# A change to a kernel

A Trainium2 kernel in raw Bass. Each change is traced through the code before it is run; then its result is given, and at the end why.

## The inputs

From the reference program:

~~~python
kernel_name = 'mk_seq_preln_d1_jaxref_r8_788ef5'
~~~

The reference program's inputs, by name, type and shape:

~~~text
L0_attn_x: float32 [16, 256, 256]
L0_attn_wq: float32 [256, 256]
L0_attn_wk: float32 [256, 256]
L0_attn_wv: float32 [256, 256]
L0_attn_wo: float32 [256, 256]
L0_ffn_gate_cp: float32 [2033]
L0_ffn_up_cp: float32 [2033]
L0_ffn_down_cp: float32 [2033]
~~~

## The kernel

This version passes the check below. Parts that the changes do not touch are left out, as marked.

~~~python
from contextlib import ExitStack
import numpy as np
import concourse.bass as bass
from concourse import mybir
F32 = mybir.dt.float32
F32R = mybir.dt.float32r
BF16 = mybir.dt.bfloat16
ALU = mybir.AluOpType
ACT = mybir.ActivationFunctionType
AX = mybir.AxisListType
B, S, D = 16, 256, 256
H, DH = 16, 16
INTER = 1024
WINDOW = 32
AHEAD = WINDOW // 2
EPS = 1e-5
SCALE = DH ** -0.5
NEG = -1e30
SEQS = 2
T = SEQS * S
TURNS = B // SEQS
TT = T // 128
KB = D // 128
IB = INTER // 128
NP = H // 2
NG = H // 4
J1 = 128 - AHEAD
W1 = S - J1
STACK = 64
MROW = 3 * DH
COMPRESSION = 128.9
NW = INTER * D
NC = max(16, int(NW / COMPRESSION))
NI = NC - 1
def spline_grid():
    t = np.linspace(0.0, NC - 1.0, NW, dtype=np.float64)
    i = np.clip(np.floor(t).astype(np.int64), 0, NC - 2)
    f = (t - i).astype(np.float32)
    first = np.searchsorted(i, np.arange(NI))
    return i, f, first, np.append(first[1:], NW) - first
GRID_I, GRID_F, FIRST, COUNT = spline_grid()
LEN = int(COUNT.min())
GI = -(-NI // 128)
assert COUNT.max() == LEN + 1
def fraction_table():
    table = np.zeros((GI * 128, LEN + 1), np.float32)
    for i in range(NI):
        table[i, :COUNT[i]] = GRID_F[FIRST[i]:FIRST[i] + COUNT[i]]
    return np.ascontiguousarray(table.reshape(GI, 128, LEN + 1).transpose(1, 0, 2)).reshape(128, -1)
def spline_runs():
    runs, i = [], 0
    while i < NI:
        n = 1
        while i + n < NI and (i + n) % 128 and FIRST[i + n] - FIRST[i] == LEN * n:
            n += 1
        runs.append((i, n))
        i += n
    return runs
N_S = SEQS * NP * 2
N_G = SEQS * NG
S1_AHEAD = 5
NORM = [("ln1a", 0), ("ln1b", 0), ("ln1a", 1), ("ln1b", 1)]
FRONT = ([("zt", 0), ("zt", 1)]
         + [("qk", i) for i in range(4)] + [("load", s) for s in range(SEQS)]
         + [("s1", i) for i in range(2 * S1_AHEAD)])
LATE = [("ot", 2), ("ot", 3), ("on", 1), ("ln2b", 0), ("xr", 1), ("wo", 2), ("wo", 3), ("z2", 0),
        ("ln2a", 1), ("ln2b", 1), ("z2", 1)]
def order(back, front, norm, early=()):
    early = dict(early)
    def chosen(*steps):
        out = []
        for name in " ".join(steps).split():
            what = name.rstrip("0123456789")
            step = (what.rstrip("_"), int(name[len(what):]))
            if step in LATE or step[0] in ("gua", "gu", "ic", "dna", "dn"):
                there = back
            elif step[0] in ("x", "ln1a", "ln1b"):
                there = norm
            elif step[0] in ("zt", "qk", "load") or (step[0] == "s1" and step[1] < 2 * S1_AHEAD):
                there = front
            else:
                there = True
            out += ([step] if there else []) + early.get(step, [])
        return out
    def pair(k):
        return f"s1_{2 * k} s1_{2 * k + 1}"
    steps = chosen("xr1 ot2 v0", pair(5), "ot3 v1 ln2b0", pair(6), "on1 v2 v3 zt0 wo2 wo3 zt1", pair(7),
                   "qk0 ln2a1 mt0 qk1 ln2b1 z2_0 qk2 z2_1 qk3 x0")
    steps += chosen("gua0 gu0 gua1 gu1 gua2 gu2 ic0 gua3 gu3 gua4 gu4 ic1 gua5 gu5")
    fill = ["gua6 ic2", "gu6", "gua7", "gu7", "gua8 ic3", "gu8", "gua9 gu9", "av0", "gua10 ic4", "gu10", "gua11 gu11",
            "av1", "gua12 ic5", "gu12", "gua13 gu13", "av2"]
    for h in range(NP):
        steps += chosen(f"sc{h}", fill[2 * h], pair(NP + h), fill[2 * h + 1])
    steps += chosen("mt1 load0 gua14 gu14 ic6 av3 gua15 gu15 ic7")
    fill = ["dna0", "ln1a0", "dna1", "ot0 ln1a1", "dn0 ln1b0", "ot1 ln1b1", "dn1", "av4", "dna2", "on0", "dn2", "av5 xr0", "dna3", "dn3",
            "av6", ""]
    for h in range(NP, 2 * NP):
        steps += chosen(f"sc{h}", fill[2 * (h - NP)])
        if h >= 2 * NP - S1_AHEAD:
            steps += chosen(pair(h - 2 * NP + S1_AHEAD))
        steps += chosen(fill[2 * (h - NP) + 1])
    steps += chosen("load1 wo0 av7 wo1 ln2a0")
    return steps + early.get("end", [])
BACK_ONLY = (LATE + [(what, i) for ib in range(IB)
                     for what, i in (("gua", 2 * ib), ("gu", 2 * ib), ("gua", 2 * ib + 1), ("gu", 2 * ib + 1), ("ic", ib))]
             + [(what, j) for j in range(TT) for what in ("dna", "dn")])
def at(turn, each, n):
    t, off = turn
    return t * each + (off * each + n + 1)
def build(nc, x, wqk, wv, wo, points, fractions, ident, identb, upper, out):
    ctx = ExitStack()
    with ctx:
        def sb(name, shape, dt=F32):
            return ctx.enter_context(nc.sbuf_tensor(name, shape, dt))
        def sem(name):
            return ctx.enter_context(nc.semaphore(name))
        qk_scratch = nc.dram_tensor("qk_scratch", (2, SEQS, 2, 2, DH, NP, S), F32, kind="Internal").ap()
        w_scratch = nc.dram_tensor("w_scratch", (3, NW), F32, kind="Internal").ap()
        ID = sb("ID", [128, 128])
        IDB = sb("IDB", [128, 128], BF16)
        UP = sb("UP", [128, 128], BF16)
        WQKh = sb("WQKh", [128, KB, 2 * D], F32R)
        WQKl = sb("WQKl", [128, KB, 2 * D], F32R)
        WV = sb("WV", [128, KB, 2 * D], F32R)
        WO = sb("WO", [128, KB, 2 * D], F32R)
        WGUh = sb("WGUh", [128, 2, KB, INTER], F32R)
        WGUl = sb("WGUl", [128, 2, KB, INTER], F32R)
        WD = sb("WD", [128, IB, 2 * D], F32R)
        X = sb("X", [128, TT, D])
        X1 = sb("X1", [128, TT, D])
        Z = sb("Z", [128, TT, D])
        ST, MV, VE, RSTD = ([sb(f"{n}{i}", [128, TT] + w) for i in range(2)]
                            for n, w in (("ST", [6]), ("MV", [2]), ("VE", []), ("RSTD", [])))
        HALF = sb("HALF", [128, SEQS])
        ZT = sb("ZT", [128, 2, KB, T], F32R)
        YT = sb("YT", [128, 2, KB, T], F32R)
        QKE = sb("QKE", [128, 2, T], F32R)
        QM = sb("QM", [128, NP, 2, T], F32R)
        KS = sb("KS", [128, NP, T], F32R)
        V = sb("V", [128, TT, H, 2, DH])
        M = sb("M", [128, SEQS, 2, H])
        P0 = sb("P0", [128, 2, 4, S])
        P1 = sb("P1", [128, 2, 4, W1])
        OT = sb("OT", [128, NG, S])
        R = sb("R", [128, H])
        VC = sb("VC", [128, D])
        MT = VC[0:H, :]
        QK_OUT = [i.rearrange("p j d -> p (j d)").rearrange("p (a t) -> p a t", a=2).bitcast(F32R)
                  for i in (P0[:, 0, :, :], P0[:, 1, :, :], QKE[:, :, :], X[:, :, :])]
        with ExitStack() as early:
            FR = early.enter_context(nc.sbuf_tensor("FR", [128, GI, LEN + 1], F32))
            SW = early.enter_context(nc.sbuf_tensor("SW", [128, 3, GI, LEN + 1], F32))
            CP = early.enter_context(nc.sbuf_tensor("CP", [128, 3, 4, GI], F32))
            CO = early.enter_context(nc.sbuf_tensor("CO", [128, 3, 3, GI], F32))
            CT = early.enter_context(nc.sbuf_tensor("CT", [128, 3, GI], F32))
        WN = SW[:, :, :, :].rearrange("p m g s -> p (m g s)")[:, 0:3 * 2 * INTER].rearrange(
            "p (m c) -> p m c", m=3)
        GU = sb("GU", [128, 2, T])
        IN = sb("IN", [128, IB, 2, T], F32R)
        RAW = P0[:, :, :, :].rearrange("p a b c -> p (a b c)")
        bank = [ctx.enter_context(nc.psum_tensor(f"bank{i}", [128, 512], F32)) for i in range(8)]
        S_BANK = bank[0:2]
        AV_BANK = bank[2]
        TURN_BANK = bank[3]
        LIN_BANK = bank[4:8]
        TURN_KT = TURN_BANK[:].rearrange("p (k t) -> p k t", k=KB)
        const_loaded, raw_loaded, points_loaded, w_stored, wn_loaded = map(sem, (
            "const_loaded", "raw_loaded", "points_loaded", "w_stored", "wn_loaded"))
        x_loaded = sem("x_loaded")
        xr_loaded, m_loaded, y_stored, qm_loaded, ks_loaded, zero_loaded = (
            [sem(f"{n}{s}") for s in range(SEQS)]
            for n in ("xr_loaded", "m_loaded", "y_stored", "qm_loaded", "ks_loaded", "zero_loaded"))
        qk_stored = [sem(f"qk_stored{n}") for n in range(4)]
        filled, raw_high, raw_low, coef_done, affine_done, cubic_done, spline_done, wt_done, wt_high, wt_low = map(
            sem, ("filled", "raw_high", "raw_low", "coef_done", "affine_done", "cubic_done", "spline_done",
                  "wt_done", "wt_high", "wt_low"))
        z_turned, qk_done, v_prod, s1_done, mt_turned, st_done, av_done, o_turned, on_turned, wo_prod = map(sem, (
            "z_turned", "qk_done", "v_prod", "s1_done", "mt_turned", "st_done", "av_done", "o_turned",
            "on_turned", "wo_prod"))
        z2_turned, gu_prod, dn_prod = map(sem, ("z2_turned", "gu_prod", "dn_prod"))
        z_high, qk_high, v_half, exp_done, ot_done, on_high, z2_high, tanh_done, in_high = map(
            sem, ("z_high", "qk_high", "v_half", "exp_done", "ot_done", "on_high", "z2_high",
                  "tanh_done", "in_high"))
        step_done, z_low, qk_split, v_done, max_done, mt_done, o_done, on_low, x1_done, z2_low = map(sem, (
            "step_done", "z_low", "qk_split", "v_done", "max_done", "mt_done", "o_done", "on_low", "x1_done",
            "z2_low"))
        gate_done, up_done, y_done, bn_on = map(sem, ("gate_done", "up_done", "y_done", "bn_on"))
        var_done, rstd_done, rows_done = ([sem(f"{n}{i}") for i in range(2)] for n in ("var", "rstd", "rows"))
        sel_done, in_low, pool_on = map(sem, ("sel_done", "in_low", "pool_on"))
        loop_sems = [x_loaded,
                     z_turned, qk_done, v_prod, s1_done, mt_turned, st_done, av_done, o_turned, on_turned,
                     wo_prod, z2_turned, gu_prod, dn_prod, z_high, qk_high, v_half, exp_done, ot_done, on_high,
                     z2_high, tanh_done, in_high, step_done, z_low, qk_split, v_done,
                     max_done, mt_done, o_done, on_low, x1_done, z2_low, gate_done, up_done, y_done, sel_done,
                     in_low] + var_done + rstd_done + rows_done + xr_loaded + m_loaded + y_stored + qk_stored
        loop_sems += qm_loaded + ks_loaded + zero_loaded
        DMA = 16
        N_QS, N_QM, N_ZERO, N_M = 2 * SEQS * DMA, 4 * DMA, 2 * DMA, 2 * DMA
        runs = spline_runs()
        extra = [int(i) for i in np.nonzero(COUNT == LEN + 1)[0]]
        W_PIECES = [(i, n, 0, LEN) for i, n in runs] + [(i, 1, LEN, 1) for i in extra]
        W_CHUNK = 6
        N_CHUNKS = -(-len(W_PIECES) // W_CHUNK)
        stores = [("ws", i) for i in range(N_CHUNKS)]
        EARLY = {("v", 3): [("sd", 2), ("sb", 2)], ("mt", 0): stores[0:1],
                 ("sc", 1): stores[1:2], ("sc", 3): stores[2:3], ("sc", 5): stores[3:4], ("sc", 6): stores[4:5],
                 ("sc", 8): stores[5:6], ("sc", 9): stores[6:7], ("sc", 10): stores[7:] + [("wl", 0)],
                 "end": [("wt", u) for u in range(12)]}
        LOADS = [("raw", 0)] + NORM
        STARTUP = (FRONT + [("x", 0)] + NORM
                   + [("co", 0), ("sa", 0), ("sa", 1), ("sa", 2), ("sd", 0), ("sb", 0), ("sd", 1), ("sb", 1)])
        FIRST_TURN = order(False, True, True, EARLY)
        MIDDLE_TURN = order(True, True, True)
        LAST_FRONT = order(True, True, False)
        LAST_TURN = order(True, False, False)
        def values(tile, h):
            return V[:, tile, h, :, :].rearrange("p a c -> p (a c)")
        def spline_bank(u):
            b = LIN_BANK[u % 4][:, :]
            return b if u < 8 else b.rearrange("p (a n) -> p a n", a=2)
        def spline_part(u, part):
            if u < 8:
                m, kb, half = u // 4, u // 2 % 2, u % 2
                return (WGUh, WGUl)[part][:, m, kb, half * 512:(half + 1) * 512]
            ib = 2 * (u - 8)
            return WD[:, ib:ib + 2, part * D:(part + 1) * D]
        def seq(buf, part, s):
            return buf[:, part, :, s * S:(s + 1) * S]
        def raw(i, n):
            return RAW[:, i * KB * D:(i + n) * KB * D].rearrange("p (k c) -> p k c", k=KB)
        def run(eng, turn):
            turn(LOADS, None, None, None, (0, 0))
            turn(STARTUP, None, None, (0, 0), (0, 1))
            turn(FIRST_TURN, None, (0, 0), (0, 1), (0, 2))
            with eng.Fori(1, TURNS - 2) as t:
                turn(MIDDLE_TURN, (t, -1), (t, 0), (t, 1), (t, 2))
            turn(LAST_FRONT, (TURNS - 3, 0), (TURNS - 2, 0), (TURNS - 1, 0), None)
            turn(LAST_TURN, (TURNS - 2, 0), (TURNS - 1, 0), None, None)
            turn(BACK_ONLY, (TURNS - 1, 0), None, None, None)
        block = ctx.enter_context(nc.Block())
        @block.sync
        def _(sp):
            def rows_of(dram, turn, s=None):
                t, off = turn
                first, n = (0, T) if s is None else (s * S, S)
                if isinstance(t, int):
                    a = (t + off) * T + first
                    v = dram[a:a + n, :]
                else:
                    v = dram[bass.ds(t * T + (off * T + first), n), :]
                return v.rearrange("(j p) d -> p j d", p=128)
            def turn(steps, b, m, f, g):
                for what, n in steps:
                    c = b if (what, n) in LATE else m
                    if what == "raw":
                        sp.dma_start(X[:], rows_of(x, (0, 0))).then_inc(x_loaded, DMA)
                        for dst, src in ((ID, ident), (IDB, identb), (UP, upper)):
                            sp.dma_start(dst[:], src).then_inc(const_loaded, DMA)
                        for i, k, w in ((0, 2, wqk), (2, 1, wv), (3, 1, wo)):
                            sp.dma_start(raw(i, k), w.rearrange("(k p) c -> p k c", p=128)).then_inc(raw_loaded, DMA)
                        sp.dma_start(CP[:], points.rearrange("p (m k g) -> p m k g", m=3, k=4)).then_inc(points_loaded, DMA)
                        sp.dma_start(FR[:], fractions.rearrange("p (g s) -> p g s", g=GI)).then_inc(points_loaded, DMA)
                    elif what == "x":
                        sp.wait_ge(qk_stored[3], at(g, N_QS, 0))
                        sp.dma_start(X[:], rows_of(x, g)).then_inc(x_loaded, DMA)
                    elif what == "mt":
                        sp.wait_ge(mt_done, at(m, SEQS, n + 1))
                        for a in range(2):
                            r = STACK * a + MROW
                            sp.dma_start(QM[r:r + 1, :, a, n * S:(n + 1) * S].bitcast(F32),
                                         MT[a * NP:(a + 1) * NP, :]).then_inc(m_loaded[n], DMA)
                    elif what == "qk":
                        sp.wait_ge(qk_split, at(f, 4, n + 1))
                        w, half = divmod(n, 2)
                        for s in range(SEQS):
                            for part in range(2):
                                sp.dma_start(qk_scratch[w, s, part, :, :, half * 4:half * 4 + 4, :].rearrange(
                                    "a d p t -> p (a d) t"), QK_OUT[n][:, part, s * S:(s + 1) * S].bitcast(F32)
                                ).then_inc(qk_stored[n], DMA)
                    elif what == "load":
                        if m is not None:
                            sp.wait_ge(st_done, at(m, N_S, (n + 1) * 2 * NP))
                        else:
                            sp.wait_ge(filled, 3)
                        tokens = slice(n * S, (n + 1) * S)
                        for a in range(2):
                            r, z = STACK * a + MROW, STACK * (1 - a)
                            sp.dma_start(QM[r:r + 1, :, a, tokens].bitcast(F32),
                                         QM[z:z + 1, :, a, tokens].bitcast(F32)).then_inc(zero_loaded[n], DMA)
                        if n == 0:
                            for i in range(4):
                                sp.wait_ge(qk_stored[i], at(f, N_QS, N_QS))
                        for a in range(2):
                            r = STACK * a
                            q, k = qk_scratch[0, n, :, a], qk_scratch[1, n, :, a]
                            sp.dma_start(QM[r:r + 2 * DH, :, a, tokens].bitcast(F32), q).then_inc(qm_loaded[n], DMA)
                            sp.dma_start(QM[r + 2 * DH:r + 3 * DH, :, a, tokens].bitcast(F32), q[0]).then_inc(qm_loaded[n], DMA)
                            sp.dma_start(KS[r:r + DH, :, tokens].bitcast(F32), k[0]).then_inc(ks_loaded[n], DMA)
                            sp.dma_start(KS[r + DH:r + 3 * DH, :, tokens].bitcast(F32), k).then_inc(ks_loaded[n], DMA)
                    elif what == "dn" and n % 2:
                        s = n // 2
                        sp.wait_ge(y_done, at(b, TT, n + 1))
                        sp.dma_start(rows_of(out, b, s), X1[:, 2 * s:2 * s + 2, :]).then_inc(y_stored[s], DMA)
                    elif what == "xr":
                        if n == 1:
                            sp.wait_ge(y_stored[n], at(c, DMA, 0))
                        elif b is not None:
                            sp.wait_ge(y_stored[n], at(b, DMA, DMA))
                        sp.dma_start(X1[:, 2 * n:2 * n + 2, :], rows_of(x, c, n)).then_inc(xr_loaded[n], DMA)
                    elif what == "ws":
                        if n == 0:
                            sp.wait_ge(spline_done, 3)
                        for i, k, a, w in W_PIECES[n * W_CHUNK:(n + 1) * W_CHUNK]:
                            column, p = divmod(i, 128)
                            c = int(FIRST[i]) + a
                            sp.dma_start(w_scratch[:, c:c + k * w].rearrange("m (p s) -> p m s", s=w),
                                         SW[p:p + k, :, column, a:a + w], allow_slow_non_contiguous=w == 1).then_inc(w_stored, DMA)
                    elif what == "wl":
                        sp.wait_ge(w_stored, DMA * len(W_PIECES))
                        for i, w in enumerate((D, D, INTER)):
                            sp.dma_start(WN[:, i, :].rearrange("p (o c) -> p o c", c=w),
                                         w_scratch[i, :].rearrange("(o p c) -> p o c", p=128, c=w)).then_inc(wn_loaded, DMA)
            for i in loop_sems:
                sp.sem_inc(i, 1)
            run(sp, turn)
            for s in range(SEQS):
                sp.wait_ge(y_stored[s], 1 + DMA * TURNS)
        @block.gpsimd
        def _(pool):
            nc.gpsimd.memset(HALF[:], -0.5).then_inc(filled, 1)
            nc.gpsimd.memset(QM[:].bitcast(F32), 0.0).then_inc(filled, 1)
            pool.wait_ge(filled, 2)
            nc.gpsimd.memset(KS[32:64, :, :].bitcast(F32), 1.0).then_inc(filled, 1)
            pool.wait_ge(filled, 3)
            nc.gpsimd.memset(KS[96:128, :, :].bitcast(F32), 1.0).then_inc(filled, 1)
            pool.wait_ge(filled, 4)
            nc.gpsimd.memset(V[:, :, :, 1, :], 1.0).then_inc(filled, 1)
            def turn(steps, b, m, f, g):
                for what, n in steps:
                    c = b if (what, n) in LATE else m
                    if what in ("ln1a", "ln2a"):
                        i, own = (0, g) if what == "ln1a" else (1, c)
                        j = slice(2 * n, 2 * n + 2)
                        pool.wait_ge(var_done[i], at(own, SEQS, n + 1))
                        nc.gpsimd.tensor_tensor(RSTD[i][:, j], VE[i][:, j], HALF[:], ALU.pow).then_inc(rstd_done[i], 1)
                    elif what == "sc" and n % 2:
                        k = n // 2 % 2
                        pool.wait_ge(exp_done, at(m, N_S, 2 * (n + 1)))
                        pool.sem_inc(pool_on, 1)
                        nc.gpsimd.affine_select(out=P0[:, k, :, 0:J1], in_=P0[:, k, :, 0:J1], pattern=[[0, 4], [1, J1]],
                                                compare_op=ALU.is_ge, fill=0.0, base=AHEAD,
                                                channel_multiplier=-1).then_inc(sel_done, 1)
                        nc.gpsimd.affine_select(out=P1[:, k, :, 0:128], in_=P1[:, k, :, 0:128], pattern=[[0, 4], [1, 128]],
                                                compare_op=ALU.is_ge, fill=0.0, base=J1 + AHEAD - 128,
                                                channel_multiplier=-1).then_inc(sel_done, 1)
                    elif what == "ic":
                        pool.wait_ge(in_high, at(b, IB, n + 1))
                        nc.gpsimd.tensor_tensor(IN[:, n, 1, :], GU[:, n % 2, :], IN[:, n, 0, :].bitcast(F32),
                                                ALU.subtract).then_inc(in_low, 1)
            run(pool, turn)
        @block.scalar
        def _(act):
            copy = lambda dst, src: nc.scalar.activation(dst, src, ACT.Copy)
            def turn(steps, b, m, f, g):
                for what, n in steps:
                    c = b if (what, n) in LATE else m
                    if what == "raw":
                        act.wait_ge(raw_loaded, 3 * DMA)
                        copy(WQKh[:], raw(0, 2)).then_inc(raw_high, 1)
                        copy(WV[:, :, 0:D], raw(2, 1)).then_inc(raw_high, 1)
                        copy(WO[:, :, 0:D], raw(3, 1)).then_inc(raw_high, 1)
                    elif what == "sa":
                        if n == 0:
                            act.wait_ge(points_loaded, 2 * DMA)
                            act.wait_ge(coef_done, 8)
                        for k in range(GI):
                            i = nc.scalar.activation(SW[:, n, k, :], FR[:, k, :], ACT.Identity,
                                                     bias=CO[:, n, 1, k:k + 1], scale=CO[:, n, 2, k:k + 1])
                        i.then_inc(affine_done, 1)
                    elif what == "sb":
                        act.wait_ge(cubic_done, 2 * n + 2)
                        for k in range(GI):
                            p = CP[:, n, 1, k:k + 1] if n < 2 else CT[:, n, k:k + 1]
                            i = nc.scalar.activation(SW[:, n, k, :], SW[:, n, k, :], ACT.Identity, bias=p,
                                                     scale=0.5 if n < 2 else 0.25)
                        i.then_inc(spline_done, 1)
                    elif what == "wt":
                        act.wait_ge(wt_done, n + 1)
                        copy(spline_part(n, 0), spline_bank(n)).then_inc(wt_high, 1)
                    elif what == "zt":
# ... lines 391 to 393 left out
                        copy(seq(ZT, 0, n), TURN_KT).then_inc(z_high, 1)
                    elif what == "qk":
                        act.wait_ge(qk_done, at(f, 4, n + 1))
                        if n == 2:
# ... lines 398 to 446 left out
        def _(dve):
# ... lines 448 to 451 left out
            def low(dst, src, high):
                return tt(dst, src, high.bitcast(F32), ALU.subtract)
            def turn(steps, b, m, f, g):
                whole = steps is not MIDDLE_TURN
                step = [0]
                def own(i):
                    step[0] += 1
                    i.then_inc(step_done, 1)
                    if whole:
                        dve.wait_ge(step_done, 1 + base[0] + step[0])
                    else:
                        dve.wait_ge(step_done, f[0] * N_STEP + (1 + base[0] - N_STEP + step[0]))
                def coef(i):
                    coefs[0] += 1
                    i.then_inc(coef_done, 1)
                    dve.wait_ge(coef_done, coefs[0])
                def cubic(i):
                    cubics[0] += 1
                    i.then_inc(cubic_done, 1)
                    dve.wait_ge(cubic_done, cubics[0])
                def residual(j, done):
                    own(tt(X1[:, j, :], X1[:, j, :], LIN_BANK[j][:, D:2 * D], ALU.add))
                    tt(X1[:, j, :], X1[:, j, :], LIN_BANK[j][:, 0:D], ALU.add).then_inc(done, 1)
                for what, n in steps:
                    c = b if (what, n) in LATE else m
                    if what == "raw":
                        dve.wait_ge(raw_high, 3)
                        low(WQKl[:], raw(0, 2), WQKh[:]).then_inc(raw_low, 1)
                        low(WV[:, :, D:2 * D], raw(2, 1), WV[:, :, 0:D]).then_inc(raw_low, 1)
                        low(WO[:, :, D:2 * D], raw(3, 1), WO[:, :, 0:D]).then_inc(raw_low, 1)
                    elif what == "co":
                        dve.wait_ge(points_loaded, 2 * DMA)
                        p0, p1, p2, p3 = (CP[:, :, i, :] for i in range(4))
                        a1, a2, a3 = (CO[:, :, i, :] for i in range(3))
                        coef(tt(a1, p2, p0, ALU.subtract))
# ... lines 487 to 492 left out
                        coef(ts(CT[:], p1, 0.5, None, ALU.mult))
                    elif what == "sd":
                        dve.wait_ge(affine_done, n + 1)
                        cubic(tt(SW[:, n], SW[:, n], FR[:], ALU.mult))
                        for k in range(GI):
                            i = stt(out=SW[:, n, k, :], in0=SW[:, n, k, :], scalar=CO[:, n, 0, k:k + 1],
                                    in1=FR[:, k, :], op0=ALU.add, op1=ALU.mult)
                        cubic(i)
                    elif what == "wt":
                        dve.wait_ge(wt_high, n + 1)
                        low(spline_part(n, 1), spline_bank(n), spline_part(n, 0)).then_inc(wt_low, 1)
                    elif what in ("ln1a", "ln2a"):
                        i, src = (0, X) if what == "ln1a" else (1, X1)
                        if what == "ln1a":
                            if n == 0:
                                dve.wait_ge(x_loaded, at(g, DMA, DMA))
                        else:
                            dve.wait_ge(x1_done, at(c, TT, 2 * n + 2))
                        js = (2 * n, 2 * n + 1)
                        for j in js:
# ... lines 513 to 529 left out
                    elif what == "qk":
                        dve.wait_ge(qk_high, at(f, 4, n + 1))
                        low(QK_OUT[n][:, 1, :], LIN_BANK[n][:], QK_OUT[n][:, 0, :]).then_inc(qk_split, 1)
                    elif what == "v":
                        dve.wait_ge(v_half, at(m, TT, n + 1))
# ... lines 535 to 564 left out
                    elif what == "wo":
                        if n % 2 == 0:
                            dve.wait_ge(xr_loaded[n // 2], at(c, DMA, DMA))
                        dve.wait_ge(wo_prod, at(c, TT, n + 1))
                        residual(n, x1_done)
# ... lines 570 to 582 left out
                    elif what == "dn":
                        dve.wait_ge(dn_prod, at(b, TT, n + 1))
                        if n == 0:
                            dve.wait_ge(x1_done, at(b, TT, TT))
                        residual(n, y_done)
                if whole:
# ... lines 589 to 593 left out
            N_STEP = 2 * SEQS + 2 * SEQS + TT + TT + TT
            run(dve, turn)
        @block.tensor
        def _(pe):
            mm = nc.tensor.matmul
            turn_to = nc.tensor.transpose
            def turn_rows(src, s, done):
                for k in range(KB):
                    for it in range(2):
                        i = turn_to(TURN_BANK[:, k * S + it * 128:k * S + (it + 1) * 128],
                                    src[:, 2 * s + it, k * 128:(k + 1) * 128], ID[:])
                i.then_inc(done, 1)
            def columns(b, part, wh, wl, act, done):
                for kb in part:
                    mm(b[:], wh[:, kb], act[:, 0, kb, :], start=kb == 0, stop=False)
                    mm(b[:], wh[:, kb], act[:, 1, kb, :], start=False, stop=False)
                    i = mm(b[:], wl[:, kb], act[:, 0, kb, :], start=False, stop=kb == KB - 1)
                if part[-1] == KB - 1:
                    i.then_inc(done, 1)
            def rows(b, blocks, part, act, w, done=None):
                for k in part:
                    if k < blocks - 1:
                        mm(b[:], act(k, 0), w[:, k, :], start=k == 0, stop=False, skip_group_check=True)
                    mm(b[:, 0:D], act(k, 1), w[:, k, 0:D], start=False, stop=False, skip_group_check=True)
                if part[-1] == blocks - 1:
                    mm(b[:], act(k, 0), w[:, k, :], start=False, stop=True, skip_group_check=True).then_inc(done, 1)
            def turn(steps, b, m, f, g):
                for what, n in steps:
                    c = b if (what, n) in LATE else m
                    if what == "raw":
                        pe.wait_ge(const_loaded, 3 * DMA)
                    elif what == "zt":
                        pe.wait_ge(rows_done[0], at(f, TT, 2 * n + 2))
# ... lines 627 to 633 left out
                    elif what == "qk":
# ... lines 635 to 637 left out
                        if n >= 2 and b is not None:
                            pe.wait_ge(x1_done, at(b, TT, n + 1))
                        elif m is not None and n == 0:
                            pe.wait_ge(v_done, at(m, TT, TT))
                        cols = slice(n * 128, (n + 1) * 128)
                        columns(LIN_BANK[n], range(KB), WQKh[:, :, cols], WQKl[:, :, cols], ZT, qk_done)
                    elif what == "v":
                        if b is None:
                            pe.wait_ge(qk_split, at(m, 4, (n + 2) % 4 + 1))
                        elif n == 0:
                            pe.wait_ge(x1_done, at(b, TT, 2))
                        rows(LIN_BANK[(n + 2) % 4], KB, range(KB), lambda k, part: ZT[:, part, k, n * 128:(n + 1) * 128], WV, v_prod)
                    elif what == "s1":
# ... lines 651 to 658 left out
                        if n < 2 * S1_AHEAD and m is not None:
                            pe.wait_ge(exp_done, at(m, N_S, N_S - 2 * S1_AHEAD + n + 1))
                        elif 2 <= n < 2 * NP:
                            pe.wait_ge(max_done, at(own_turn, N_S, n - 1))
# ... lines 663 to 685 left out
                    elif what == "sc":
# ... lines 687 to 689 left out
                        for jt in range(2):
# ... lines 691 to 694 left out
                            elif f is not None and n > 2 * NP - S1_AHEAD:
                                pe.wait_ge(max_done, at(f, N_S, u - 1 - N_S + 2 * S1_AHEAD))
                            else:
                                pe.wait_ge(exp_done, at(m, N_S, u - 1))
                            mm(S_BANK[jt][:, 0:2 * w], KS[:, p, s * S + jt * 128:s * S + jt * 128 + 128],
                               QM[:, p, :, s * S + (S - w):s * S + S], start=True, stop=True).then_inc(st_done, 1)
                    elif what == "av":
                        if n == 0:
                            pe.wait_ge(filled, 5)
                            pe.wait_ge(v_done, at(m, TT, TT))
                        pe.wait_ge(sel_done, at(m, 2 * N_G, 2 * n + 2))
# ... lines 706 to 727 left out
                    elif what == "wo":
                        if n % 2 == 0:
                            pe.wait_ge(on_low, at(c, SEQS, n // 2 + 1))
                        if n >= 2 and m is not None:
                            pe.wait_ge(v_done, at(m, TT, n - 1))
                        elif n >= 2:
                            pe.wait_ge(y_done, at((c[0] - 1, c[1]), TT, n + 1))
                        elif b is not None:
                            pe.wait_ge(y_done, at(b, TT, n + 1))
                        else:
                            pe.wait_ge(qk_split, at(f, 4, n + 1))
                        rows(LIN_BANK[n], KB, range(KB), lambda k, part: YT[:, part, k, n * 128:(n + 1) * 128], WO, wo_prod)
                    elif what == "z2":
                        pe.wait_ge(rows_done[1], at(c, TT, 2 * n + 2))
                        if n == 0 and m is not None:
                            pe.wait_ge(mt_done, at(m, SEQS, 1))
                        elif n == 0:
                            pe.wait_ge(on_low, at(c, SEQS, SEQS))
                        else:
                            pe.wait_ge(z2_low, at(c, SEQS, 1))
                        turn_rows(Z, n, z2_turned)
                    elif what in ("gua", "gu"):
                        if n == 0:
                            pe.wait_ge(z2_low, at(b, SEQS, SEQS))
                        if what == "gua" and n >= 4:
                            pe.wait_ge((gate_done, up_done)[n % 2], at(b, IB, n // 2 - 1))
                        elif what == "gua" and f is not None:
                            pe.wait_ge(qk_split, at(f, 4, n + 1))
                        elif what == "gua" and n == 0:
                            pe.wait_ge(x1_done, at(b, TT, TT))
                            if m is not None:
                                pe.wait_ge(v_done, at(m, TT, TT))
                        cols = slice(n // 2 * 128, (n // 2 + 1) * 128)
# ... lines 761 to 764 left out
                            pe.wait_ge((gate_done, up_done)[n % 2], at(b, IB, IB - 1 + n // 2))
                        if n == 0:
                            pe.wait_ge(in_low, at(b, IB, IB // 2 if what == "dna" else IB))
                        rows(LIN_BANK[n], IB, range(IB // 2) if what == "dna" else range(IB // 2, IB),
                             lambda k, part: IN[:, k, part, n * 128:(n + 1) * 128], WD, dn_prod)
                    elif what == "wt":
                        if n == 0:
                            pe.wait_ge(wn_loaded, 3 * DMA)
                            pe.wait_ge(qk_split, at(f, 4, 4))
                            pe.wait_ge(x1_done, at(m, TT, 2))
                        elif n >= 4:
                            pe.wait_ge(wt_low, n - 3)
                        for q in range(4):
                            if n < 8:
                                w, kb, ob = n // 4, n // 2 % 2, n % 2 * 4 + q
                                src = WN[:, w, ob * D + kb * 128:ob * D + kb * 128 + 128]
                            else:
                                ib, hb = 2 * (n - 8) + q // 2, q % 2
                                src = WN[:, 2, hb * INTER + ib * 128:hb * INTER + ib * 128 + 128]
                            i = turn_to(LIN_BANK[n % 4][:, q * 128:(q + 1) * 128], src, ID[:])
                        i.then_inc(wt_done, 1)
                        if n == 11:
                            pe.wait_ge(wt_low, 12)
            run(pe, turn)
def kernel(L0_attn_x, L0_attn_wq, L0_attn_wk, L0_attn_wv, L0_attn_wo, L0_ffn_gate_cp, L0_ffn_up_cp,
           L0_ffn_down_cp):
    import ml_dtypes
    import concourse.bacc as bacc
    from concourse.bass_utils import run_bass_kernel_spmd
    def windows(cp):
        cp = np.asarray(cp)
        at = np.clip(np.arange(GI * 128)[None, :] + np.arange(-1, 3)[:, None], 0, NC - 1)
        return cp[at].reshape(4, GI, 128)
    points = np.stack([windows(c) for c in (L0_ffn_gate_cp, L0_ffn_up_cp, L0_ffn_down_cp)])
    arrays = {
        "x": np.asarray(L0_attn_x).reshape(B * S, D),
        "wqk": np.concatenate([np.asarray(L0_attn_wq).T, np.asarray(L0_attn_wk).T], axis=1),
        "wv": np.asarray(L0_attn_wv).T,
        "wo": np.asarray(L0_attn_wo).T,
        "points": points.transpose(3, 0, 1, 2).reshape(128, -1),
        "fractions": fraction_table(),
        "ident": np.eye(128, dtype=np.float32),
        "identb": np.eye(128, dtype=ml_dtypes.bfloat16),
        "upper": (np.triu(np.ones((128, 128)), 1) * NEG).astype(ml_dtypes.bfloat16),
    }
    arrays = {k: np.ascontiguousarray(v) for k, v in arrays.items()}
    nc = bacc.Bacc("TRN2", target_bir_lowering=False, num_devices=1)
    args = [nc.dram_tensor(k, v.shape, mybir.dt.from_np(v.dtype), kind="ExternalInput").ap()
            for k, v in arrays.items()]
    out = nc.dram_tensor("out", (B * S, D), F32, kind="ExternalOutput").ap()
    build(nc, *args, out)
    r = run_bass_kernel_spmd(nc, [arrays], core_ids=[0])
    return r.results[0]["out"].reshape(B, S, D)
~~~

## The check

Each version is built for the chip and then run in the instruction-level simulator with its race detector on. The run must end, and the outputs must be finite and agree with the reference within bounds. A version can fail by a data race, a semaphore race, a deadlock, NaN or inf, wrong values, a read of memory that it has not written, or a refusal by the build. The simulator fills memory that was never written with NaN and refuses most reads of bytes that still belong to an earlier tile.

## Change 1, to the kernel above

~~~diff
--- before.py
+++ after.py
@@ -61,8 +61,7 @@
 S1_AHEAD = 5
 NORM = [("ln1a", 0), ("ln1b", 0), ("ln1a", 1), ("ln1b", 1)]
 FRONT = ([("zt", 0), ("zt", 1)]
-         + [("qk", i) for i in range(4)] + [("load", s) for s in range(SEQS)]
-         + [("s1", i) for i in range(2 * S1_AHEAD)])
+         + [("qk", i) for i in range(4)] + [("load", s) for s in range(SEQS)])
 LATE = [("ot", 2), ("ot", 3), ("on", 1), ("ln2b", 0), ("xr", 1), ("wo", 2), ("wo", 3), ("z2", 0),
         ("ln2a", 1), ("ln2b", 1), ("z2", 1)]
 def order(back, front, norm, early=()):
@@ -164,8 +163,8 @@
         TURN_BANK = bank[3]
         LIN_BANK = bank[4:8]
         TURN_KT = TURN_BANK[:].rearrange("p (k t) -> p k t", k=KB)
-        const_loaded, raw_loaded, points_loaded, w_stored, wn_loaded = map(sem, (
-            "const_loaded", "raw_loaded", "points_loaded", "w_stored", "wn_loaded"))
+        const_loaded, raw_loaded, points_loaded, w_stored, w_stored_pool, wn_loaded = map(sem, (
+            "const_loaded", "raw_loaded", "points_loaded", "w_stored", "w_stored_pool", "wn_loaded"))
         x_loaded = sem("x_loaded")
         xr_loaded, m_loaded, y_stored, qm_loaded, ks_loaded, zero_loaded = (
             [sem(f"{n}{s}") for s in range(SEQS)]
@@ -201,14 +200,15 @@
         W_PIECES = [(i, n, 0, LEN) for i, n in runs] + [(i, 1, LEN, 1) for i in extra]
         W_CHUNK = 6
         N_CHUNKS = -(-len(W_PIECES) // W_CHUNK)
+        POOL_CHUNKS = (1, 3, 5)
         stores = [("ws", i) for i in range(N_CHUNKS)]
-        EARLY = {("v", 3): [("sd", 2), ("sb", 2)], ("mt", 0): stores[0:1],
-                 ("sc", 1): stores[1:2], ("sc", 3): stores[2:3], ("sc", 5): stores[3:4], ("sc", 6): stores[4:5],
-                 ("sc", 8): stores[5:6], ("sc", 9): stores[6:7], ("sc", 10): stores[7:] + [("wl", 0)],
-                 "end": [("wt", u) for u in range(12)]}
+        first = [("s1", i) for i in range(2 * S1_AHEAD)]
         LOADS = [("raw", 0)] + NORM
-        STARTUP = (FRONT + [("x", 0)] + NORM
-                   + [("co", 0), ("sa", 0), ("sa", 1), ("sa", 2), ("sd", 0), ("sb", 0), ("sd", 1), ("sb", 1)])
+        STARTUP = (FRONT[:2] + [("fill", 0), ("co", 0), ("split", 0), ("sa", 0)] + FRONT[2:]
+                   + [("x", 0), ("sa", 1), ("sd", 0), ("sa", 2), ("sd", 1), ("sb", 0), ("sd", 2), ("sb", 1), ("sb", 2)]
+                   + first + NORM + stores)
+        EARLY = {("sc", 2 * i): [("wt", 3 * i - 9 + j) for j in range(3)] for i in range(3, 7)}
+        EARLY["sc", 0] = [("wl", 0)]
         FIRST_TURN = order(False, True, True, EARLY)
         MIDDLE_TURN = order(True, True, True)
         LAST_FRONT = order(True, True, False)
@@ -238,6 +238,12 @@
             turn(LAST_TURN, (TURNS - 2, 0), (TURNS - 1, 0), None, None)
             turn(BACK_ONLY, (TURNS - 1, 0), None, None, None)
         block = ctx.enter_context(nc.Block())
+        def store(queue, n, done):
+            for i, k, a, w in W_PIECES[n * W_CHUNK:(n + 1) * W_CHUNK]:
+                column, p = divmod(i, 128)
+                c = int(FIRST[i]) + a
+                queue.dma_start(w_scratch[:, c:c + k * w].rearrange("m (p s) -> p m s", s=w),
+                                SW[p:p + k, :, column, a:a + w], allow_slow_non_contiguous=w == 1).then_inc(done, DMA)
         @block.sync
         def _(sp):
             def rows_of(dram, turn, s=None):
@@ -281,7 +287,7 @@
                         if m is not None:
                             sp.wait_ge(st_done, at(m, N_S, (n + 1) * 2 * NP))
                         else:
-                            sp.wait_ge(filled, 3)
+                            sp.wait_ge(filled, 4)
                         tokens = slice(n * S, (n + 1) * S)
                         for a in range(2):
                             r, z = STACK * a + MROW, STACK * (1 - a)
@@ -307,16 +313,13 @@
                         elif b is not None:
                             sp.wait_ge(y_stored[n], at(b, DMA, DMA))
                         sp.dma_start(X1[:, 2 * n:2 * n + 2, :], rows_of(x, c, n)).then_inc(xr_loaded[n], DMA)
-                    elif what == "ws":
-                        if n == 0:
-                            sp.wait_ge(spline_done, 3)
-                        for i, k, a, w in W_PIECES[n * W_CHUNK:(n + 1) * W_CHUNK]:
-                            column, p = divmod(i, 128)
-                            c = int(FIRST[i]) + a
-                            sp.dma_start(w_scratch[:, c:c + k * w].rearrange("m (p s) -> p m s", s=w),
-                                         SW[p:p + k, :, column, a:a + w], allow_slow_non_contiguous=w == 1).then_inc(w_stored, DMA)
+                    elif what == "ws" and n not in POOL_CHUNKS:
+                        sp.wait_ge(spline_done, 3)
+                        store(sp, n, w_stored)
                     elif what == "wl":
-                        sp.wait_ge(w_stored, DMA * len(W_PIECES))
+                        pooled = sum(len(W_PIECES[i * W_CHUNK:(i + 1) * W_CHUNK]) for i in POOL_CHUNKS)
+                        sp.wait_ge(w_stored, DMA * (len(W_PIECES) - pooled))
+                        sp.wait_ge(w_stored_pool, DMA * pooled)
                         for i, w in enumerate((D, D, INTER)):
                             sp.dma_start(WN[:, i, :].rearrange("p (o c) -> p o c", c=w),
                                          w_scratch[i, :].rearrange("(o p c) -> p o c", p=128, c=w)).then_inc(wn_loaded, DMA)
@@ -328,13 +331,7 @@
         @block.gpsimd
         def _(pool):
             nc.gpsimd.memset(HALF[:], -0.5).then_inc(filled, 1)
-            nc.gpsimd.memset(QM[:].bitcast(F32), 0.0).then_inc(filled, 1)
-            pool.wait_ge(filled, 2)
-            nc.gpsimd.memset(KS[32:64, :, :].bitcast(F32), 1.0).then_inc(filled, 1)
-            pool.wait_ge(filled, 3)
-            nc.gpsimd.memset(KS[96:128, :, :].bitcast(F32), 1.0).then_inc(filled, 1)
-            pool.wait_ge(filled, 4)
-            nc.gpsimd.memset(V[:, :, :, 1, :], 1.0).then_inc(filled, 1)
+            pool.wait_ge(filled, 1)
             def turn(steps, b, m, f, g):
                 for what, n in steps:
                     c = b if (what, n) in LATE else m
@@ -353,6 +350,17 @@
                         nc.gpsimd.affine_select(out=P1[:, k, :, 0:128], in_=P1[:, k, :, 0:128], pattern=[[0, 4], [1, 128]],
                                                 compare_op=ALU.is_ge, fill=0.0, base=J1 + AHEAD - 128,
                                                 channel_multiplier=-1).then_inc(sel_done, 1)
+                    elif what == "fill":
+                        nc.gpsimd.memset(QM[:].bitcast(F32), 0.0).then_inc(filled, 1)
+                        pool.wait_ge(filled, 2)
+                        nc.gpsimd.memset(KS[32:64, :, :].bitcast(F32), 1.0).then_inc(filled, 1)
+                        pool.wait_ge(filled, 3)
+                        nc.gpsimd.memset(KS[96:128, :, :].bitcast(F32), 1.0).then_inc(filled, 1)
+                        pool.wait_ge(filled, 4)
+                        nc.gpsimd.memset(V[:, :, :, 1, :], 1.0).then_inc(filled, 1)
+                    elif what == "ws" and n in POOL_CHUNKS:
+                        pool.wait_ge(spline_done, 3)
+                        store(pool, n, w_stored_pool)
                     elif what == "ic":
                         pool.wait_ge(in_high, at(b, IB, n + 1))
                         nc.gpsimd.tensor_tensor(IN[:, n, 1, :], GU[:, n % 2, :], IN[:, n, 0, :].bitcast(F32),
@@ -364,7 +372,7 @@
             def turn(steps, b, m, f, g):
                 for what, n in steps:
                     c = b if (what, n) in LATE else m
-                    if what == "raw":
+                    if what == "split":
                         act.wait_ge(raw_loaded, 3 * DMA)
                         copy(WQKh[:], raw(0, 2)).then_inc(raw_high, 1)
                         copy(WV[:, :, 0:D], raw(2, 1)).then_inc(raw_high, 1)
@@ -474,7 +482,7 @@
                     tt(X1[:, j, :], X1[:, j, :], LIN_BANK[j][:, 0:D], ALU.add).then_inc(done, 1)
                 for what, n in steps:
                     c = b if (what, n) in LATE else m
-                    if what == "raw":
+                    if what == "split":
                         dve.wait_ge(raw_high, 3)
                         low(WQKl[:], raw(0, 2), WQKh[:]).then_inc(raw_low, 1)
                         low(WV[:, :, D:2 * D], raw(2, 1), WV[:, :, 0:D]).then_inc(raw_low, 1)
@@ -735,7 +743,7 @@
                         elif b is not None:
                             pe.wait_ge(y_done, at(b, TT, n + 1))
                         else:
-                            pe.wait_ge(qk_split, at(f, 4, n + 1))
+                            pe.wait_ge(wt_low, 12)
                         rows(LIN_BANK[n], KB, range(KB), lambda k, part: YT[:, part, k, n * 128:(n + 1) * 128], WO, wo_prod)
                     elif what == "z2":
                         pe.wait_ge(rows_done[1], at(c, TT, 2 * n + 2))
@@ -771,7 +779,6 @@
                         if n == 0:
                             pe.wait_ge(wn_loaded, 3 * DMA)
                             pe.wait_ge(qk_split, at(f, 4, 4))
-                            pe.wait_ge(x1_done, at(m, TT, 2))
                         elif n >= 4:
                             pe.wait_ge(wt_low, n - 3)
                         for q in range(4):
@@ -783,8 +790,6 @@
                                 src = WN[:, 2, hb * INTER + ib * 128:hb * INTER + ib * 128 + 128]
                             i = turn_to(LIN_BANK[n % 4][:, q * 128:(q + 1) * 128], src, ID[:])
                         i.then_inc(wt_done, 1)
-                        if n == 11:
-                            pe.wait_ge(wt_low, 12)
             run(pe, turn)
 def kernel(L0_attn_x, L0_attn_wq, L0_attn_wk, L0_attn_wv, L0_attn_wo, L0_ffn_gate_cp, L0_ffn_up_cp,
            L0_ffn_down_cp):
~~~

### Trace

1. The hunks in order.
   - `FRONT` loses its ten `s1` steps.
   - A semaphore `w_stored_pool` is added.
   - `POOL_CHUNKS`, `first`, `STARTUP` and `EARLY` are rewritten. This moves `fill`, `co`, `split`, `sa`/`sd`/`sb`, `ws`, `wl` and `wt`, and touches SW, WN, P0 (as RAW) and LIN_BANK.
   - A shared `store` helper reads SW and writes w_scratch.
   - `load` waits `filled` 4 instead of 3.
   - `ws` is divided between SP and Pool, and `wl` waits on both store semaphores.
   - Pool's memsets of QM, KS and V move into `fill`.
   - The ACT and DVE branch `raw` becomes `split`.
   - PE `wo` waits `wt_low` 12 instead of `qk_split`.
   - PE `wt` drops its `x1_done` wait and its final `wt_low` 12 wait.

2. Sizes. NC = 2033, NI = 2032, GI = 16. 262143 = 129·2032 + 15, so LEN = 129, with 16 intervals of 130 (0, 135, 270, ..., 2031). Runs break at 15 column boundaries and after 15 of the long intervals, which gives 31 runs. `W_PIECES` has 31 + 16 = 47 entries, and N_CHUNKS = 8. Chunks 1, 3 and 5 are full, so Pool stores 18 pieces and SP 29. `wl` waits `w_stored` 464 and `w_stored_pool` 288. Both are full totals, so mixed partial DMA increments cannot satisfy them early. The last chunk holds 5 pieces, which `len(W_PIECES) - pooled` handles.

3. Is every chunk stored exactly once? SP takes `n not in POOL_CHUNKS` (0, 2, 4, 6, 7) and Pool takes 1, 3, 5. Each side waits `spline_done` 3 first. The pieces cover disjoint columns of w_scratch. The copies are F32 to F32, which is legal from the Pool queue. `("ws", n)` is now only in STARTUP, before `wl` in SP's order. Closed.

4. Spline chain. DVE's startup order is zt, co, split, qk, sd0, sd1, sd2. ACT's is zt, split, sa0, qk, sa1, sa2, sb0, sb1, sb2. `sd n` waits `affine_done` n+1, and `sb n` waits `cubic_done` 2n+2, i.e. 2, 4, 6. DVE's own count goes 1 to 6 in the order sd0, sd1, sd2. Can ACT sa0 block DVE split? DVE needs `raw_high` 3, which ACT gives before sa0. ACT needs `coef_done` 8, which DVE gives in `co`, before split. No cycle. `sb 2` reads CT, written within `co`.

5. Does `split` come too late for its users? RAW is P0: wqk occupies P0[:,0], and wv and wo occupy P0[:,1]. QK_OUT[0] and QK_OUT[1] are the same halves. ACT `qk` writes after `qk_done`, so PE's qk must follow `raw_low`. PE's lines 635 to 637, where that wait would stand, are left out. If the wait is for 3, all raw reads end before any QK_OUT write. If it is for 1 only, ACT's qk1 write could meet DVE's wv/wo subtraction, which formerly preceded the z chain and now follows it. This stays an open risk; no printed line shows the fault.

6. Pool start. `pool.wait_ge(filled, 1)` orders HALF before the LOADS `ln1a` pow. `fill` then takes `filled` through 2, 3, 4, 5. Each waited value has one producer order, because every memset but the last is waited before the next is issued. SP `load` writes KS[0:48] and KS[64:112], which overlap the memsets of KS[32:64] (value 3) and KS[96:128] (value 4). Its new wait for 4 covers both, and QM at 2. PE `av` waits 5 for V's ones. `fill` precedes Pool's later waits, and its own waits are on `filled` alone. Closed.

7. `s1` in startup now follows qk, load and the spline work on all engines. PE `s1` for n≥2 waits `max_done` of an earlier s1, and DVE reaches s1 after sd2. sd2 needs sa2, and ACT reaches that after qk3. PE's qk steps are already before s1, so no wait points forward. SP `x0` waits `qk_stored[3]` 1+64, while `load` already waits all four `qk_stored`. NORM for g waits `x_loaded` and comes after `x0`. DVE's `own` count in STARTUP holds the same steps as before, so `base` is unchanged at the printed places.

8. `wl` in FIRST_TURN comes after sc0. WN is SW's first 6144 of 6240 floats. Its writers must follow the ACT and DVE accesses to SW and the DMA reads. The stores waited for `spline_done` 3, and `wl` waits for all the stores. PE `wt 0` waits `wn_loaded` 3·16. SP's earlier steps, qk, mt0 and x0, depend only on turn positions before sc0. No wait of SP before `wl` needs sc6 or later.

9. `wt` placement: i=3..6 gives sc6: 0,1,2; sc8: 3,4,5; sc10: 6,7,8; sc12: 9,10,11. All twelve appear once and in order. Banks are LIN_BANK[u%4]. Who holds those banks before? v0 to v3 and then qk of turn 1; `qk_split` (f) 4 covers the qk banks, and PE's qk follows v with its `v_done` wait. wt3 uses bank 3, still free. wt4 waits `wt_low` 1 for bank 0, and wt11 waits 8 for bank 3. ACT and DVE have the same positions, and ACT's copy completes before DVE's subtraction through `wt_high`. No engine waits for a later position.

10. The removed `x1_done` wait guarded banks 0 and 1 against wo0 and wo1, when wt came after them. Now wo0 and wo1 come after wt, and the `else` branch (b None, n<2, only FIRST_TURN) waits `wt_low` 12, so all four banks have been read. Between wt11 and wo0 PE runs sc, av, ot, on and s1. In a middle turn those positions are interleaved with dn groups in LIN_BANK, so they can hardly use it; part of their code is left out.

11. The removed wait after wt11 also protected WGUh, WGUl and WD. First use is gua in the loop's turn. PE has by then passed `wt_low` 12 at wo0, and DVE's 12 follows `wt_high` 12. IN and GU, which reuse the early tensors' bytes, are produced from `gu_prod` only after that. v0 of the next turn (bank 2) is also behind it. Closed.

12. DVE and ACT reach wt between score steps. The printed PE sc waits are `exp_done`/`max_done` values of earlier tiles. wt0 needs only the DMA chain and `qk_split` (f) 4, so it is a delay and not a cycle. One more semaphore fits, and no SBUF is added.

13. Weighing. The riskiest new access is the wt transposes into LIN_BANK in the middle of the first turn. It is closed by `qk_split` (f) 4 before and `pe.wait_ge(wt_low, 12)` at wo0 after. The moved `split` over P0 rests on an unseen `raw_low` wait; a race there is the only remaining candidate. No printed line gives a failure, so the forecast is a pass.

Verdict before the run: it passes the check (chance of passing: 83 in 100).

### Result

The version passed the check.

## Why change 1 passed

A near version failed with a data race:

~~~text
RaceCondition: Single-core race (core 0)
READ(HALF) without proper synchronization with prior op WRITE(HALF) which is Pool instruction #5, but this READ is only synchronized with Pool instructions through #4.
Prior Instruction I-437 :  PL Memset out=[dt.float32@HALF_set:[[2, 128], [1, 2]]] mode=Const constant=3204448256  update:S[filled]++1
Current Instruction I-439 :  PL TensorTensor wait:S[var0]>=2 out=[dt.float32@RSTD0_set:[[4, 128], [1, 2]]] in=[dt.float32@VE0_set:[[4, 128], [1, 2]], dt.float32@HALF_set:[[2, 128], [1, 2]]] op=AluOpType.pow  update:S[rstd0]++1
~~~

From that version to this one (the hunks that bear on the fault; 9 others are left out):

~~~diff
--- before.py
+++ after.py
@@ -313,4 +332,5 @@
         def _(pool):
             nc.gpsimd.memset(HALF[:], -0.5).then_inc(filled, 1)
+            pool.wait_ge(filled, 1)
             def turn(steps, b, m, f, g):
                 for what, n in steps:
~~~

The easiest place to break is Pool's first `pow`. `LOADS` runs `NORM` before `("fill", 0)`, so `ln1a` reads `HALF` before any of `fill`'s waits on `filled`. `pool.wait_ge(filled, 1)`, right after the memset, keeps it right: only the `HALF` memset can bring `filled` to 1 there.

The near version lacked that line. Its message pairs the `HALF` memset I-437 with I-439, the `pow`, whose only wait is `S[var0]>=2`. In the kernel before the change, `pool.wait_ge(filled, 2)` and the later waits stood ahead of the first turn and covered `HALF`.

The deciding rule is the message's: Pool queue order alone does not make a write visible to a later read. The Trainium skill warns of this for partitions that a different core wrote. Here both operands span the same 128 partitions, so the chip's behaviour without the wait is not run.

The moved transposes are also guarded: `wt` 0 waits `wn_loaded` and four `qk_split` counts, units from 4 on wait `wt_low`, and `wo` 0 waits `wt_low` 12 before reusing the banks. The stores use one semaphore per queue, and `wl` waits both full totals, 464 and 288.

The trace in hindsight. The forecast was right. Step 6 decided it, naming `pool.wait_ge(filled, 1)` as what orders `HALF` before the `pow`; steps 2, 9 and 10 closed the stores and the banks. One detail of step 10 is false: no `ot` step runs between `wt` 11 and `wo` 0. `ot0` and `ot1` come before `sc11`, and `ot2` and `ot3` are in `LATE`; the steps between are `on0`, `sc`, `s1` and `av`. Its conclusion about the banks is not affected. The recount agrees: 31 runs and 16 long intervals give 47 pieces, 29 on SP and 18 on Pool. Step 5 left open whether `split` ends before ACT's `qk` writes over P0, since the `raw_low` wait is left out; the pass settles that for the simulator only. Steps 10 and 12 rested partly on left-out `sc`, `av` and `s1` lines.

To carry over. When memsets with their completion waits are moved later in a Pool program, check that every setup write left behind, such as a constant tile, is still covered by a wait or an explicit drain before its first Pool reader.
